# A change to a kernel

A Trainium2 kernel in raw Bass. Each change is traced through the code before it is run; then its result is given, and at the end why.

## The inputs

From the reference program:

~~~python
kernel_name = 'mk_flamingo_gated_d2_seqx_r4_8584e7'
~~~

The reference program's inputs, by name, type and shape:

~~~text
x: float32 [8, 256, 512]
ctx_2048: float32 [8, 256, 512]
g_xattn: float32 [2]
g_ffn: float32 [2]
L0_xattn_Wi: float32 [1536, 16]
L0_xattn_bi: float32 [16]
L0_xattn_Wf: float32 [1536, 16]
L0_xattn_bf: float32 [16]
L0_xattn_ln_scale: float32 [512]
L0_ffn_w1: float32 [2048, 512]
L0_ffn_w2: float32 [2048, 512]
L0_ffn_w3: float32 [512, 2048]
L1_xattn_Wq: float32 [512, 2048]
L1_xattn_Wk: float32 [512, 512]
L1_xattn_Wv: float32 [512, 512]
L1_xattn_Wo: float32 [2048, 512]
L1_xattn_q_norm_w: float32 [128]
L1_xattn_k_norm_w: float32 [128]
L1_ffn_pweight: float32 [512, 512, 4]
L1_ffn_nweight: float32 [512, 512, 4]
L1_ffn_exps: float32 [4]
L1_ffn_bexps: float32 [4]
L1_ffn_mask_weight: float32 [4]
L1_ffn_scale: float32 [1]
L1_ffn_pbias: float32 [512, 4]
L1_ffn_nbias: float32 [512, 4]
L1_ffn_biasscale: float32 [1]
~~~

## The kernel

This version passes the check below. Parts that the changes do not touch are left out, as marked.

~~~python
from contextlib import ExitStack, contextmanager
import concourse.bass as bass
from concourse import mybir
DT = mybir.dt
F32, F32R, BF16 = DT.float32, DT.float32r, DT.bfloat16
ALU = mybir.AluOpType
ACT = mybir.ActivationFunctionType
AX = mybir.AxisListType
P = 128
B, S, E = 8, 256, 512
TPB = S // P
NT = B * TPB
EC = E // P
# ... lines 14 to 19 left out
class Chain:
    def __init__(self, eng, sem):
        self.eng, self.sem, self.n, self.base = eng, sem, 0, 0
    def start(self, base):
        self.base, self.n = base, 0
    def link(self, ins):
        self.n += 1
        ins.then_inc(self.sem, 1)
        self.eng.wait_ge(self.sem, self.base + self.n)
def fence(eng, sem):
    eng.sem_inc(sem, 1)
class Core:
# ... lines 32 to 37 left out
        self.gate = self.sb(ctx, "gate", [P, 4], F32)
        self.bank = [ctx.enter_context(nc.psum_tensor(f"bank{i}", [P, 512], F32)) for i in range(8)]
    def sb(self, ctx, name, shape, dt):
        return ctx.enter_context(self.nc.sbuf_tensor(name, shape, dt))
    def sem(self, name):
        s = self.phase_ctx.enter_context(self.nc.semaphore(name))
        self.phase_sems.append(s)
        return s
    @contextmanager
    def phase(self):
        with ExitStack() as self.phase_ctx:
# ... lines 49 to 57 left out
            with self.nc.Block() as block:
                @block.gpsimd
                def _(pool):
                    for a, b in runs:
                        pool.sem_clear(range(a, b + 1))
def constants(core):
    nc, t = core.nc, core.t
    with ExitStack() as ph:
        raw = core.sb(ph, "gate_raw", [P, 4], F32)
        loaded, made, zeroed = core.sem("gate_loaded"), core.sem("const_made"), core.sem("const_zeroed")
        block = ph.enter_context(nc.Block())
        @block.sync
        def _(sp):
            sp.dma_start(raw[:, 0:2], t["g_xattn"].rearrange("(a n) -> a n", a=1).to_broadcast([P, 2])).then_inc(loaded, 16)
            sp.dma_start(raw[:, 2:4], t["g_ffn"].rearrange("(a n) -> a n", a=1).to_broadcast([P, 2])).then_inc(loaded, 16)
        @block.gpsimd
        def _(pool):
            pool.memset(core.ident[:], 0.0).then_inc(zeroed, 1)
            pool.memset(core.ident_bf[:], 0.0).then_inc(zeroed, 1)
            pool.memset(core.ones[:], 1.0)
            pool.memset(core.neg_half[:], -0.5)
            pool.wait_ge(zeroed, 2)
            for m in (core.ident, core.ident_bf):
                pool.affine_select(out=m[:], in_=m[:], compare_op=ALU.not_equal, fill=1.0,
                                   base=0, pattern=[[-1, P]], channel_multiplier=1).then_inc(made, 1)
        @block.scalar
        def _(act):
            act.wait_ge(loaded, 32)
            act.activation(core.gate[:], raw[:], ACT.Tanh).then_inc(made, 1)
NH, DH = 16, 32
VW = DH + 1
NKV, HD = 4, 128
BLK = 3 * P
# ... lines 91 to 157 stand in the diff
        w = {
            "wg_hi": sb("wg_hi", [P, 2 * EC, P], F32R), "wg_lo": sb("wg_lo", [P, 2 * EC, P], F32R),
            "wkv_hi": sb("wkv_hi", [P, 2, EC, E], F32R), "wkv_lo": sb("wkv_lo", [P, 2, EC, E], F32R),
            "b_i": sb("b_i", [P, 1]), "b_f": sb("b_f", [P, 1]),
            "w_qk": sb("w_qk", [HD, 1]), "ln_g": sb("ln_g", [P, E]),
            "sel": sb("sel", [96, NH, P], BF16), "mask": sb("mask", [P, P], BF16),
# ... lines 164 to 177 stand in the diff
        C = sb("C", [P, 2, BLK])
        h_raw = sb("h_raw", [P, 2, TPB, NH, VW])
        h_sq = sb("h_sq", [P, TPB * NH, DH])
        h_n = sb("h_n", [P, TPB * NH, DH])
        n_abs_s, n_den, n_inv, h_mu, h_ss, h_ve, h_rs = (
            sb(n, [P, TPB * NH]) for n in ("rs_abs", "den", "den_inv", "h_mu", "h_ss", "h_ve", "h_rs"))
        k_raw = sb("k_raw", [P, TPB, NKV, HD])
# ... lines 185 to 190 stand in the diff
        small = core.bank[2]
# ... lines 192 to 198 stand in the diff
        @block.sync
        def _(sp):
            def load(b):
                sp.dma_start(core.x[:, bass.ds(TPB * b, TPB), :],
                             t["x"][bass.ds(b, 1), :, :].rearrange("a (t p) e -> p (a t) e", p=P)).then_inc(s["x_in"], 16)
                sp.wait_ge(s["x_in"], 16 * (b + 1))
                fence(sp, s["sp_fence"])
                sp.wait_ge(s["tr"], 4 * b)
                sp.wait_ge(s["v_cp"], b)
                fence(sp, s["sp_fence"])
                sp.dma_start(ctx_in[:], t["ctx_2048"][bass.ds(b, 1), :, :].rearrange("a (t p) e -> p (a t) e", p=P)
                             ).then_inc(s["ctx_in"], 16)
            def store(b):
                sp.wait_ge(s["kt_ev"], 2 * (b + 1))
                sp.wait_ge(s["kv_ev"], 4 * (b + 1))
                fence(sp, s["sp_fence"])
                sp.dma_start(core.kT_d[bass.ds(b, 1), :, :].rearrange("a p n -> p (a n)"),
                             kT_out[:].rearrange("p a b -> p (a b)")).then_inc(s["store"], 16)
                sp.dma_start(core.v_d[bass.ds(b, 1), :, :].rearrange("a p n -> p (a n)"),
# ... lines 218 to 224 stand in the diff
            turn_i(0)
            with sp.Fori(1, B - 1) as i:
                turn_i(i)
            store(B - 1)
        @block.vector
        def _(dve):
            ch = Chain(dve, s["chain"])
            hc = Chain(dve, s["h_chain"])
            NCH, NHC = 11, 6
            def layer_norm(b, p):
# ... lines 235 to 238 left out
                fence(dve, s["fence"])
# ... lines 240 to 242 left out
                dve.tensor_scalar(veps[:], mv[:, :, 1], LN_EPS, None, ALU.add).then_inc(s["pool_var"], 1)
            def normalised(b, p):
                dve.wait_ge(s["pool_rstd"], b + 1)
                dve.wait_ge(s["tr"], 4 * b)
                for j in range(TPB):
                    last = dve.tensor_scalar(xln[:, j, :], core.x[:, bass.ds(TPB * b + j, 1), :].rearrange("p a e -> p (a e)"),
                                             mv[:, j, 0:1], rstd[:, j:j + 1], ALU.subtract, ALU.mult)
                last.then_inc(s["xln_rdy"], 1)
            def lo_parts(b, p, fills):
                for f in fills:
                    dve.wait_ge(s["hi"], 4 * b + f + 1)
                    hi, lo = (xT_hi, xT_lo) if f < 2 else (cT_hi, cT_lo)
                    j = f % 2
                    dve.tensor_tensor(lo[:, p, :, j * P:(j + 1) * P], ring[f % 2][:].rearrange("p (c n) -> p c n", c=EC),
                                      hi[:, p, :, j * P:(j + 1) * P].bitcast(F32), ALU.subtract).then_inc(s["lo"], 1)
            def gate_rows(b, p):
                dve.wait_ge(s["gates"], b + 1)
                ch.link(dve.tensor_scalar(f_pre[:], small[32:32 + NH, 0:S], w["b_f"][32:32 + NH, :], None, ALU.add))
                dve.scalar_tensor_tensor(out=n_abs[:], in0=f_pre[:], scalar=-1.0, in1=f_pre[:], op0=ALU.mult,
# ... lines 262 to 266 left out
                ch.link(dve.tensor_tensor_scan(F[:], w["ones_row"][:], log_f[:], 0.0, ALU.mult, ALU.add))
                ch.link(dve.scalar_tensor_tensor(out=a_row[:], in0=small[0:NH, 0:S], scalar=w["b_i"][0:NH, :], in1=F[:],
                                                 op0=ALU.add, op1=ALU.subtract))
                ch.link(dve.tensor_tensor_scan(M_row[:], a_row[:], a_row[:], -3e38, ALU.max, ALU.max))
            def gate_parts(b, p):
                dve.wait_ge(s["small_tr"], b)
                dve.tensor_copy(w["stack"][0:NH, :], a_row[:])
                dve.scalar_tensor_tensor(out=w["stack"][32:32 + NH, :], in0=M_row[:], scalar=-1.0, in1=F[:], op0=ALU.mult,
                                         op1=ALU.subtract).then_inc(s["stack_rdy"], 1)
                ch.link(dve.tensor_scalar(w["ms"][0:NH, p, :], M_row[:], -1.0, None, ALU.mult))
                ch.link(dve.scalar_tensor_tensor(out=resid1[:], in0=M_row[:], scalar=-1.0, in1=w["ms"][0:NH, p, :],
                                                 op0=ALU.mult, op1=ALU.subtract))
                ch.link(dve.tensor_copy(mid[:], resid1[:]))
                dve.tensor_copy(w["ms"][32:32 + NH, p, :], mid[:])
                dve.tensor_tensor(w["ms"][64:64 + NH, p, :], resid1[:], mid[:], ALU.subtract).then_inc(s["ms_rdy"], 1)
            def key_stats(b, p):
                dve.wait_ge(s["k_sq"], b + 1)
                ch.link(dve.tensor_reduce(k_ss[:], k_sq[:].rearrange("p t n d -> p (t n) d"), AX.X, ALU.add))
                dve.tensor_scalar(k_me[:], k_ss[:], 1.0 / HD, RMS_EPS, ALU.mult, ALU.add).then_inc(s["k_ms"], 1)
            def weighted(b, p, h):
                dve.wait_ge(s["S_mm"], NH * b + h + 1)
                dve.wait_ge(s["D_rdy"], NH * b + h + 1)
                if h >= 2:
                    dve.wait_ge(s["CV_mm"], NH * b + h - 1)
                else:
                    dve.wait_ge(s["CV_mm"], NH * b)
                dve.scalar_tensor_tensor(out=C[:, h % 2, :], in0=psS[h % 2][:, 0:BLK], scalar=DH ** -0.5, in1=D[:, h % 2, :],
                                         op0=ALU.mult, op1=ALU.mult).then_inc(s["C_rdy"], 1)
            def head_norm(b, p):
                h4 = h_raw[:, p, :, :, :].rearrange("p t h d -> p (t h) d")
                dve.wait_ge(s["h_ev"], 4 * (b + 1))
                dve.wait_ge(s["e_n"], b + 1)
                hc.link(dve.scalar_tensor_tensor(out=n_abs_s[:], in0=h4[:, :, DH], scalar=-1.0, in1=h4[:, :, DH],
                                                 op0=ALU.mult, op1=ALU.max))
                hc.link(dve.scalar_tensor_tensor(out=n_den[:], in0=n_abs_s[:], scalar=MLSTM_EPS,
                                                 in1=e_norm_eps[:, p, :, :].rearrange("p t h -> p (t h)"), op0=ALU.add, op1=ALU.max))
                hc.link(dve.reciprocal(n_inv[:], n_den[:]))
                dve.wait_ge(s["h_out"], b)
                hc.link(dve.tensor_tensor(h_n[:], h4[:, :, 0:DH], n_inv[:].unsqueeze(2).to_broadcast([P, TPB * NH, DH]),
                                          ALU.mult))
                hc.link(dve.tensor_reduce(h_mu[:], h_n[:], AX.X, ALU.add))
                dve.scalar_tensor_tensor(out=h_n[:], in0=h_mu[:].unsqueeze(2).to_broadcast([P, TPB * NH, DH]), scalar=-1.0 / DH,
                                         in1=h_n[:], op0=ALU.mult, op1=ALU.add).then_inc(s["h_cent"], 1)
            def head_var(b, p):
                dve.wait_ge(s["h_sq"], b + 1)
                hc.link(dve.tensor_reduce(h_ss[:], h_sq[:], AX.X, ALU.add))
                dve.tensor_scalar(h_ve[:], h_ss[:], 1.0 / DH, MLSTM_EPS, ALU.mult, ALU.add).then_inc(s["h_var"], 1)
            def heads(b, p, nxt, prev):
# ... lines 315 to 318 left out
                for h in range(NH):
# ... lines 320 to 335 left out
                            key_stats(nxt, 1 - p)
                    if prev is not None:
                        if h == 4:
                            head_norm(prev, 1 - p)
# ... lines 340 to 353 stand in the diff
                heads(2 * i + 2, 0, 2 * i + 3, 2 * i + 1)
            heads(0, 0, 1, None)
            turn_i(0)
            with dve.Fori(1, B // 2 - 1) as i:
# ... lines 358 to 364 left out
        def _(pool):
            def proj_a(b, p):
                pool.wait_ge(s["pool_var"], b + 1)
                pool.tensor_tensor(rstd[:], veps[:], core.neg_half[:, 0:TPB], ALU.pow).then_inc(s["pool_rstd"], 1)
            def proj_b(b, p):
                pool.wait_ge(s["kv_ev"], 4 * b + 2)
                pool.tensor_tensor(k_sq[:], k_raw[:], k_raw[:], ALU.mult).then_inc(s["k_sq"], 1)
                pool.wait_ge(s["en_rdy"], b + 1)
                fence(pool, s["pool_fence"])
                pool.tensor_scalar(e_norm_eps[:, p, :, :], e_norm[:, p, :, :], MLSTM_EPS, None, ALU.add).then_inc(s["e_n"], 1)
                pool.wait_ge(s["k_ms"], b + 1)
                pool.tensor_tensor(k_rs[:], k_me[:], core.neg_half[:, 0:TPB * NKV], ALU.pow).then_inc(s["k_rs"], 1)
                pool.wait_ge(s["k_rs"], b + 1)
                pool.wait_ge(s["kt_tr"], 2 * b)
                kf = k_hat[:].rearrange("p t n d -> p (t n) d")
                pool.tensor_tensor(kf, k_raw[:].rearrange("p t n d -> p (t n) d"),
                                   k_rs[:].unsqueeze(2).to_broadcast([P, TPB * NKV, HD]), ALU.mult).then_inc(s["k_hat"], 1)
            def head_square(b):
                pool.wait_ge(s["h_cent"], b + 1)
                pool.tensor_tensor(h_sq[:], h_n[:], h_n[:], ALU.mult).then_inc(s["h_sq"], 1)
            def epilogue(b):
                pool.wait_ge(s["h_var"], b + 1)
                pool.tensor_tensor(h_rs[:], h_ve[:], neg_half32, ALU.pow).then_inc(s["h_cent2"], 1)
                pool.wait_ge(s["h_cent2"], 3 * b + 1)
                pool.tensor_tensor(h_n[:], h_n[:], h_rs[:].unsqueeze(2).to_broadcast([P, TPB * NH, DH]), ALU.mult).then_inc(s["h_cent2"], 1)
                pool.wait_ge(s["h_cent2"], 3 * b + 2)
                hx = h_n[:].rearrange("p (t h) d -> p t (h d)", t=TPB)
                pool.tensor_tensor(hx, hx, w["ln_g"][:].unsqueeze(1).to_broadcast([P, TPB, E]), ALU.mult).then_inc(s["h_cent2"], 1)
                pool.wait_ge(s["h_cent2"], 3 * b + 3)
                xs = core.x[:, bass.ds(TPB * b, TPB), :]
                pool.tensor_tensor(xs, xs, hx, ALU.add).then_inc(s["h_out"], 1)
            s["h_cent2"] = core.sem("p1_h_scaled")
            neg_half32 = core.neg_half[:, 0:1].to_broadcast([P, TPB * NH])
            def project(b, p, prev):
                proj_a(b, p)
                if prev is not None:
                    head_square(prev)
                    epilogue(prev)
                proj_b(b, p)
# ... lines 404 to 410 stand in the diff
                turn_i(i)
            for b in (B - 2, B - 1):
                head_square(b)
                epilogue(b)
        @block.scalar
        def _(act):
            def hi_parts(b, p, fills):
                for f in fills:
                    act.wait_ge(s["tr"], 4 * b + f + 1)
                    hi = xT_hi if f < 2 else cT_hi
                    j = f % 2
                    act.activation(hi[:, p, :, j * P:(j + 1) * P], ring[f % 2][:].rearrange("p (c n) -> p c n", c=EC),
                                   ACT.Copy).then_inc(s["hi"], 1)
            def value_copy(b, p):
                act.wait_ge(s["ctx_in"], 16 * (b + 1))
                if not (isinstance(b, int) and b < 2):
                    act.wait_ge(s["CV_mm"], NH * (b - 1))
                act.activation(w["v_aug"][:, p, :, :, 0:DH], ctx_in[:].rearrange("p t (h d) -> p t h d", h=NH), ACT.Copy
                               ).then_inc(s["v_cp"], 1)
            def gate_log(b, p):
                act.wait_ge(s["g_abs"], b + 1)
                act.activation(e_abs[:], n_abs[:], ACT.Exp).then_inc(s["g_exp"], 1)
                act.wait_ge(s["g_exp"], b + 1)
                act.activation(l_abs[:], e_abs[:], ACT.Ln, bias=1.0).then_inc(s["g_ln"], 1)
            def kv_copy(b, p, fills):
                for f in fills:
                    act.wait_ge(s["kv_mm"], 4 * b + f + 1)
                    if f == 0:
                        act.wait_ge(s["k_hat"], b)
# ... lines 440 to 442 left out
                    act.activation(dst, ring[f % 2][:], ACT.Copy).then_inc(s["kv_ev"], 1)
            def small_copy(b, p):
                act.wait_ge(s["small_tr"], b + 1)
                v = small[:, 256:512].rearrange("p (t n) -> p t n", t=TPB)
                act.activation(aT[:, p, :, :], v[:, :, 0:NH], ACT.Copy).then_inc(s["small_used"], 1)
                if not (isinstance(b, int) and b < 2):
                    act.wait_ge(s["h_cent"], b - 1)
                act.activation(e_norm[:, p, :, :], v[:, :, 32:32 + NH], ACT.Exp).then_inc(s["en_rdy"], 1)
            def kT_copy(b, p, f):
# ... lines 452 to 454 left out
                act.activation(kT_out[:, :, f * P:(f + 1) * P], ring[f % 2][:].rearrange("p (n t) -> p n t", n=NKV),
                               ACT.Copy, scale=w["w_qk"][:]).then_inc(s["kt_ev"], 1)
            def decay(b, p, h):
# ... lines 458 to 464 left out
                act.activation(D[:, h % 2, 0:S], psE[h % 2][:, 0:S], ACT.Exp, bias=aT[:, p, 0, h:h + 1])
                act.activation(D[:, h % 2, S:BLK], psE[h % 2][:, S:BLK], ACT.Exp, bias=aT[:, p, 1, h:h + 1]).then_inc(s["D_rdy"], 1)
            def h_copy(b, p, g):
                act.wait_ge(s["CV_mm"], NH * b + 4 * (g + 1))
                if g == 0 and not (isinstance(b, int) and b < 2):
                    act.wait_ge(s["h_cent"], b - 1)
                act.activation(h_raw[:, p, :, 4 * g:4 * g + 4, :],
                               psH[:, 0:TPB * 4 * VW].rearrange("p (t h d) -> p t h d", t=TPB, h=4), ACT.Copy).then_inc(s["h_ev"], 1)
            def heads(b, p, nxt):
                for h in range(NH):
# ... lines 475 to 480 stand in the diff
                            hi_parts(nxt, 1 - p, (0, 1))
                        if h == 3:
                            hi_parts(nxt, 1 - p, (2, 3))
                        if h == 4:
# ... lines 485 to 491 left out
                        if h == 15:
                            kv_copy(nxt, 1 - p, (2,))
                    if h >= 5 and h % 4 == 1:
                        h_copy(b, p, h // 4 - 1)
# ... lines 496 to 503 stand in the diff
            def turn_i(i):
                heads(2 * i, 0, 2 * i + 1)
                heads(2 * i + 1, 1, 2 * i + 2)
            turn_i(0)
# ... lines 508 to 512 left out
        def _(pe):
            def turn(b, p, fills):
                for f in fills:
                    if f < 2:
                        if not (isinstance(b, int) and b == 0):
                            pe.wait_ge(s["kv_ev"], 4 * b - 1 + f)
                    else:
                        pe.wait_ge(s["lo"], 4 * b + f - 1)
# ... lines 521 to 536 left out
            def gates(b, p, first=0, end=GATE_PASSES):
                if first == 0:
                    pe.wait_ge(s["lo"], 4 * b + 4)
# ... lines 540 to 545 left out
            def kv(b, p, f, first=0, end=KV_PASSES):
                g, j = f // 2, f % 2
                if first == 0:
                    pe.wait_ge(s["lo"], 4 * b + 3 + min(f, 1))
# ... lines 550 to 563 left out
            def key_turn(b, nxt, f):
                pe.wait_ge(s["k_hat"], b + 1)
                if nxt is None:
                    pe.wait_ge(s["kv_ev"], 4 * b + 3 + f)
                else:
                    pe.wait_ge(s["lo"], 4 * nxt + 3 + f)
# ... lines 570 to 572 left out
            def scores(b, p, h):
# ... lines 574 to 577 left out
                ms = w["ms"]
                pe.matmul(e[:, 0:S], w["sel"][:, h, :], ms[:, p, :], start=True, stop=True)
                pe.matmul(e[:, 0:P], core.ident_bf[:], w["mask"][:], start=False, stop=True, skip_group_check=True)
                pe.matmul(e[:, S:BLK], w["sel"][:, h, :], ms[:, p, P:S], start=True, stop=True, skip_group_check=True)
                pe.matmul(e[:, S:BLK], core.ident_bf[:], w["mask"][:], start=False, stop=True, skip_group_check=True).then_inc(s["E_mm"], 1)
                pe.wait_ge(s["C_rdy"], NH * b + max(h - 1, 0))
                c, r = h // 4, slice(32 * (h % 4), 32 * (h % 4) + 32)
                three(q[:, 0:S], [((cT_hi[r, p, c, 0:P], cT_lo[r, p, c, 0:P]), (xT_hi[r, p, c, :], xT_lo[r, p, c, :]))])
                three(q[:, S:BLK], [((cT_hi[r, p, c, P:S], cT_lo[r, p, c, P:S]), (xT_hi[r, p, c, P:S], xT_lo[r, p, c, P:S]))]
                      ).then_inc(s["S_mm"], 1)
            def values(b, p, h):
                pe.wait_ge(s["C_rdy"], NH * b + h + 1)
                if h % 4 == 0:
                    pe.wait_ge(s["h_ev"], 4 * b + h // 4)
                o = h % 4 * VW
                va = w["v_aug"]
                pe.matmul(psH[:, o:o + VW], C[:, h % 2, 0:P], va[:, p, 0, h, :], start=True, stop=True)
                o += 4 * VW
                pe.matmul(psH[:, o:o + VW], C[:, h % 2, P:S], va[:, p, 0, h, :], start=True, stop=False)
                pe.matmul(psH[:, o:o + VW], C[:, h % 2, S:BLK], va[:, p, 1, h, :], start=False, stop=True).then_inc(s["CV_mm"], 1)
            def heads(b, p, nxt):
                pe.wait_ge(s["v_cp"], b + 1)
                for h in range(NH):
# ... lines 601 to 610 left out
                            small_turn(nxt, 1 - p)
                        for f, first, end in KV_PARTS.get(h, ()):
                            kv(nxt, 1 - p, f, first, end)
                    scores(b, p, h)
                    if h >= 1:
# ... lines 616 to 626 stand in the diff
            turn_i(0)
            with pe.Fori(1, B // 2 - 1) as i:
                turn_i(i)
            heads(B - 2, 0, B - 1)
            heads(B - 1, 1, None)
# ... lines 632 to 634 left out
PLANE_COLS = EC * E * NBITS // NT
# ... lines 636 to 638 left out
def phase2_weights(core, w1T, w3T, w_scale, plane_w):
    nc, t = core.nc, core.t
    with ExitStack() as st:
        win = [core.sb(st, f"w_in{g}", [P, FC, E], F32) for g in range(3)]
        asum, tsum = core.sb(st, "w_asum", [P, 3, 4], F32), core.sb(st, "w_tsum", [P, 3], F32)
        mean, inv = core.sb(st, "w_mean", [P, 4], F32), core.sb(st, "w_inv", [P, 4], F32)
        loaded = [[core.sem(f"p2w_loaded{g}_{q}") for q in range(4)] for g in range(3)]
        summed, summed_act, total, scaled, rounded, clipped, turned, ev_act, ev_dve, chain = (
            core.sem("p2w_" + n) for n in ("summed", "summed_act", "total", "scaled", "rounded", "clipped", "turned", "ev_act", "ev_dve", "chain"))
        block = st.enter_context(nc.Block())
        ring = core.bank[0:4]
        COLS = FC * E // 4
        junk = core.sb(st, "w_junk", [P, COLS], BF16)
        vec, cf = core.sb(st, "b_vec", [P, 5, NBITS], F32), core.sb(st, "b_cf", [P, 3, NBITS], F32)
        pb = core.sb(st, "b_pb", [P, 2, EC, NBITS], F32)
        half = core.sb(st, "b_half", [P, EC, 2], F32)
        br, ba, bs = (core.sb(st, n, [P, EC], F32) for n in ("b_br", "b_ba", "b_bs"))
        vec_in, bias_in, mask_th, small, clipped_b, signed, gb_ready, gb_out = (
            core.sem("p2w_" + n) for n in ("vec_in", "bias_in", "mask_th", "small", "bias_clip", "bias_sign", "bias_made", "bias_out"))
# ... lines 658 to 668 left out
        def _(sp):
            for i, n in enumerate(("L1_ffn_exps", "L1_ffn_bexps", "L1_ffn_mask_weight")):
                sp.dma_start(vec[:, i, :], t[n].rearrange("(a n) -> a n", a=1).to_broadcast([P, NBITS])).then_inc(vec_in, 16)
            for i, n in enumerate(("L1_ffn_scale", "L1_ffn_biasscale")):
                sp.dma_start(vec[:, 3 + i, 0:1], t[n].rearrange("(a n) -> a n", a=1).to_broadcast([P, 1])).then_inc(vec_in, 16)
            for i, n in enumerate(("L1_ffn_pbias", "L1_ffn_nbias")):
                sp.dma_start(pb[:, i, :, :], t[n].rearrange("(p c) n -> p c n", c=EC)).then_inc(bias_in, 16)
            for g, name in enumerate(("L0_ffn_w1", "L0_ffn_w2")):
                for q in range(4):
                    sp.dma_start(win[g][:, 4 * q:4 * q + 4, :], t[name].rearrange("(r p) e -> p r e", p=P)[:, 4 * q:4 * q + 4, :]
                                 ).then_inc(loaded[g][q], 16)
            for q in range(4):
                sp.dma_start(w3_view()[:, q, :], t["L0_ffn_w3"].rearrange("(r p) f -> p r f", p=P)[:, q, :]).then_inc(loaded[2][q], 16)
            sp.wait_ge(gb_ready, 1)
            sp.dma_start(core.gb_d.rearrange("(p c) -> p c", c=EC), br[:]).then_inc(gb_out, 16)
            sp.wait_ge(gb_out, 16)
        @block.gpsimd
        def _(pool):
            pc = Chain(pool, small)
            pool.wait_ge(vec_in, 80)
            pool.wait_ge(mask_th, 1)
            pc.link(pool.tensor_scalar(cf[:, 1, :], cf[:, 0, :], 1.0, 0.25, ALU.add, ALU.mult))
            pc.link(pool.tensor_tensor(cf[:, 2, :], cf[:, 1, :], vec[:, 0, :], ALU.mult))
            pc.link(pool.tensor_scalar(plane_w[:], cf[:, 2, :], vec[:, 3, 0:1], None, ALU.mult))
            pool.wait_ge(bias_in, 32)
            pc.link(pool.tensor_tensor(pb[:, 0], pb[:, 0], pb[:, 1], ALU.subtract))
            pc.link(pool.tensor_tensor(pb[:, 0], pb[:, 0], vec[:, 1, :].unsqueeze(1).to_broadcast([P, EC, NBITS]), ALU.mult))
            pc.link(pool.tensor_tensor(half[:], pb[:, 0, :, 0:2], pb[:, 0, :, 2:4], ALU.add))
            pc.link(pool.tensor_tensor(br[:], half[:, :, 0], half[:, :, 1], ALU.add))
            pool.tensor_scalar(br[:], br[:], -1.0, 1.0, ALU.max, ALU.min).then_inc(clipped_b, 1)
            pool.wait_ge(signed, 2)
            pc.link(pool.tensor_scalar(ba[:], ba[:], STEP, ROUND, ALU.mult, ALU.add))
            pc.link(pool.tensor_scalar(ba[:], ba[:], -ROUND, 1.0 / STEP, ALU.add, ALU.mult))
            pc.link(pool.tensor_tensor(ba[:], ba[:], bs[:], ALU.mult))
            pool.tensor_scalar(br[:], ba[:], vec[:, 4, 0:1], core.gate[:, 3:4], ALU.mult, ALU.mult).then_inc(gb_ready, 1)
        @block.vector
        def _(dve):
            ch = Chain(dve, chain)
            def abs_sum(g, q):
                dve.wait_ge(loaded[g][q], 16)
                ch.link(dve.tensor_reduce(asum[:, g, q:q + 1], part(g, q), AX.X, ALU.add, apply_absolute_value=True))
            for q in (0, 2):
                abs_sum(0, q)
            for g in range(3):
                dve.wait_ge(summed_act, 2 * (g + 1))
                dve.tensor_reduce(tsum[:, g:g + 1], asum[:, g, :], AX.X, ALU.add).then_inc(summed, 1)
                dve.wait_ge(total, g + 1)
                ch.link(dve.tensor_scalar(mean[:, g:g + 1], core.bank[7][:, g:g + 1], 1.0 / (FF * E), QEPS, ALU.mult, ALU.max))
                dve.reciprocal(inv[:, g:g + 1], mean[:, g:g + 1]).then_inc(scaled, 1)
                dve.tensor_scalar(w_scale[:, g:g + 1], mean[:, g:g + 1], 1.0 / QMAX, None, ALU.mult)
                for q in range(5):
                    if q < 4:
                        dve.wait_ge(rounded, 4 * g + q + 1)
                        dve.tensor_scalar(part(g, q), part(g, q), ROUND - 1.0, ROUND + 1.0, ALU.max, ALU.min).then_inc(clipped, 1)
                    if q > 0:
                        for f in range(g * FC + 4 * q - 3, g * FC + 4 * q, 2):
                            dve.wait_ge(turned, f + 1)
                            dve.tensor_scalar(*evac(f), -ROUND, None, ALU.add).then_inc(ev_dve, 1)
                    if g < 2 and q in (1, 3):
                        abs_sum(g + 1, q - 1)
        @block.scalar
        def _(act):
            def abs_sum(g, q):
                act.wait_ge(loaded[g][q], 16)
                if g or q > 1:
                    act.wait_ge(summed_act, 2 * g + q // 2)
                act.activation(junk[:], part(g, q), ACT.Abs, accum_out=asum[:, g, q:q + 1]).then_inc(summed_act, 1)
            act.wait_ge(vec_in, 80)
            act.activation(cf[:, 0, :], vec[:, 2, :], ACT.Tanh, scale=0.5).then_inc(mask_th, 1)
            act.wait_ge(clipped_b, 1)
            act.activation(ba[:], br[:], ACT.Abs).then_inc(signed, 1)
            act.activation(bs[:], br[:], ACT.Sign).then_inc(signed, 1)
            for q in (1, 3):
                abs_sum(0, q)
            for g in range(3):
                act.wait_ge(scaled, g + 1)
                for q in range(5):
                    if q < 4:
                        act.activation(part(g, q), part(g, q), ACT.Copy, scale=inv[:, g:g + 1], bias=ROUND).then_inc(rounded, 1)
                    if q > 0:
                        for f in range(g * FC + 4 * q - 4, g * FC + 4 * q, 2):
                            act.wait_ge(turned, f + 1)
                            out, src = evac(f)
                            act.activation(out, src, ACT.Copy, bias=-ROUND).then_inc(ev_act, 1)
                    if g < 2 and q in (2, 4):
                        abs_sum(g + 1, q - 1)
        @block.tensor
        def _(pe):
            for g in range(3):
                pe.wait_ge(summed, g + 1)
                pe.matmul(core.bank[7][:, g:g + 1], core.ones[:], tsum[:, g:g + 1], start=True, stop=True).then_inc(total, 1)
                for f in range(g * FC, (g + 1) * FC):
                    r = f % FC
                    if f >= 4:
                        pe.wait_ge(ev_dve if f % 2 else ev_act, (f - 4) // 2 + 1)
                    pe.wait_ge(clipped, 4 * g + r // 4 + 1)
                    for c in range(4):
                        src = win[g][:, r, c * P:(c + 1) * P] if g < 2 else w3_view()[:, r // 4, (4 * (r % 4) + c) * P:(4 * (r % 4) + c + 1) * P]
                        mm = pe.transpose(ring[f % 4][:, c * P:(c + 1) * P], src, core.ident[:])
                    mm.then_inc(turned, 1)
def phase2(core):
    nc, t = core.nc, core.t
    with ExitStack() as ph:
        sb = lambda name, shape, dt=F32: core.sb(ph, name, shape, dt)
# ... lines 773 to 777 left out
        veps, rstd, amax, ms, ms_eps, r2, m, rm, cq = (
# ... lines 779 to 796 left out
        s = {n: core.sem("p2_" + n) for n in names}
        block = ph.enter_context(nc.Block())
# ... lines 799 to 801 left out
        def _(sp):
# ... lines 803 to 833 left out
        def _(dve):
# ... lines 835 to 860 left out
            def h_sums(n, p):
                hc.start(NHC * n)
                dve.wait_ge(s["sq"], NSL * (n + 1))
                dve.tensor_reduce(hs[:], hss[:, p, :], AX.X, ALU.add).then_inc(s["hs"], 1)
# ... lines 865 to 873 left out
            def h_evac(n, f):
                dve.wait_ge(s["h_tr"], 4 * n + f + 1)
                dve.tensor_scalar(hT[:, 4 * f:4 * f + 4, :], ring[1][:].rearrange("p (c n) -> p c n", c=4), -ROUND, None,
                                  ALU.add).then_inc(s["ev_dve"], 1)
            def residual(n, p):
                dve.wait_ge(s["o_mm"], n + 1)
                dve.scalar_tensor_tensor(out=x_tile(n), in0=psO[:], scalar=out_s[:, p:p + 1], in1=x_tile(n), op0=ALU.mult,
                                         op1=ALU.add).then_inc(s["res"], 1)
# ... lines 882 to 921 left out
        def _(pool):
            pc, hc = Chain(pool, s["pool_chain"]), Chain(pool, s["pool_h_chain"])
            NPC, NHC = 5, 3
            def norm(n):
# ... lines 926 to 935 left out
                pool.tensor_tensor(xc[:], xc[:], rstd[:].to_broadcast([P, E]), ALU.mult).then_inc(s["xc"], 1)
# ... lines 937 to 953 left out
            def sum_planes(n, p):
                pool.wait_ge(s["plane_th"], n + 1)
                d = planes[:, p, 0, :]
                pool.tensor_tensor(d, d, planes[:, p, 1, :], ALU.subtract).then_inc(s["plane_chain"], 1)
# ... lines 958 to 962 left out
                pool.tensor_tensor(halves[:], dv[:, :, 0:2], dv[:, :, 2:4], ALU.add).then_inc(s["plane_sub"], 1)
                pool.wait_ge(s["plane_sub"], n + 1)
                pool.tensor_tensor(wsum[:, bass.ds(PLANE_COLS // NBITS * n, PLANE_COLS // NBITS)], halves[:, :, 0], halves[:, :, 1],
                                   ALU.add).then_inc(s["plane_sum"], 1)
# ... lines 967 to 983 left out
        def _(act):
            def y_round(n):
                act.wait_ge(s["cq"], n + 1)
                act.wait_ge(s["x_tr"], n)
                act.activation(y[:], xc[:], ACT.Copy, scale=cq[:], bias=ROUND).then_inc(s["y"], 1)
# ... lines 989 to 1006 left out
            def h_round(n, p, q):
                act.wait_ge(s["c3"], n + 1)
                v = h[:, p, q * SL:(q + 1) * SL]
                act.activation(v, v, ACT.Copy, scale=c3[:], bias=ROUND).then_inc(s["yh"], 1)
# ... lines 1011 to 1058 left out
        def _(pe):
# ... lines 1060 to 1132 left out
def phase3(core):
    nc, t = core.nc, core.t
    with ExitStack() as ph:
        sb = lambda name, shape, dt=F32: core.sb(ph, name, shape, dt)
# ... lines 1137 to 1157 left out
        s = {n: core.sem("p3_" + n) for n in names}
        block = ph.enter_context(nc.Block())
# ... lines 1160 to 1174 left out
        def _(sp):
# ... lines 1176 to 1202 left out
            for c in range(2, WPARTS):
                sp.wait_ge(s["w_lo"], c - 1)
# ... lines 1205 to 1218 left out
        def _(dve):
            ch = Chain(dve, s["chain"])
            def w_low(c):
                src, hi, lo = weight_part(c)
                dve.wait_ge(s["w_hi"], c + 1)
                dve.tensor_tensor(lo, src, hi.bitcast(F32), ALU.subtract).then_inc(s["w_lo"], 1)
            def norm(n, p):
# ... lines 1226 to 1231 left out
                dve.tensor_scalar(veps[:], mv[:, 1:2], LN_EPS, None, ALU.add).then_inc(s["veps"], 1)
            def normalised(n, p):
                dve.wait_ge(s["rstd"], n + 1)
                dve.wait_ge(s["x_tr"], n)
                dve.tensor_scalar(xln[:], x_in[:, p, :], mv[:, 0:1], rstd[:], ALU.subtract, ALU.mult).then_inc(s["xln"], 1)
            def x_low(n):
                dve.wait_ge(s["x_hi"], n + 1)
                dve.tensor_tensor(xT_lo[:], psT[:].rearrange("p (c n) -> p c n", c=EC), xT_hi[:].bitcast(F32),
                                  ALU.subtract).then_inc(s["x_lo"], 1)
            def kv_low(b, g):
                dve.wait_ge(s["kv_hi"], 2 * NKV * b + 2 * g + 1)
                dve.tensor_tensor(k_lo[:, g, :], k_in[:, g, :], k_hi[:, g, :].bitcast(F32), ALU.subtract).then_inc(s["kv_lo"], 1)
                dve.wait_ge(s["kv_hi"], 2 * NKV * b + 2 * g + 2)
                dve.tensor_tensor(v_lo[:, :, g, :], v_in[:, :, g, :], v_hi[:, :, g, :].bitcast(F32), ALU.subtract).then_inc(s["kv_lo"], 1)
            def q_stats(u, p):
                dve.wait_ge(s["q_sq"], u + 1)
                dve.tensor_reduce(q_ss[:], q_sq[:], AX.X, ALU.add).then_inc(s["q_me"], 1)
                dve.wait_ge(s["q_me"], 2 * u + 1)
                dve.tensor_scalar(q_me[:], q_ss[:], 1.0, RMS_EPS * HD, ALU.mult, ALU.add).then_inc(s["q_me"], 1)
            def q_low(u):
                dve.wait_ge(s["q_hi"], u + 1)
                dve.tensor_tensor(qT_lo[:], psT[:].rearrange("p (h n) -> p h n", h=GH), qT_hi[:].bitcast(F32),
                                  ALU.subtract).then_inc(s["q_lo"], 1)
# ... lines 1255 to 1270 left out
            def p_low(u):
                for j in range(TPB):
                    dve.wait_ge(s["p_hi"], 2 * u + j + 1)
                    dve.tensor_tensor(pT_lo[:, j, :], psP[j][:], pT_hi[:, j, :].bitcast(F32), ALU.subtract).then_inc(s["p_lo"], 1)
# ... lines 1275 to 1333 left out
        def _(pool):
# ... lines 1335 to 1378 left out
        def _(act):
            def w_high(c):
                src, hi, lo = weight_part(c)
# ... lines 1382 to 1462 left out
        def _(pe):
# ... lines 1464 to 1553 left out
def phase4(core, out):
    nc = core.nc
    with ExitStack() as ph:
        sb = lambda name, shape, dt=F32: core.sb(ph, name, shape, dt)
        NP = NT // 2
        wsum = sb("b_wsum", [P, EC, E])
        w_hi, w_lo = (sb(n, [P, EC, E], F32R) for n in ("b_w_hi", "b_w_lo"))
# ... lines 1561 to 1568 left out
        block = ph.enter_context(nc.Block())
# ... lines 1570 to 1574 left out
        def _(sp):
            def load(i):
                sp.dma_start(x[:, bass.ds(2 * i, 2), :], core.x3_d[bass.ds(2 * i, 2), :, :].rearrange("n p e -> p n e")
                             ).then_inc(s["x_in"], 16)
                sp.wait_ge(s["x_in"], 16 * (i + 1))
                fence(sp, s["fence"])
            def store(i):
                sp.wait_ge(s["y"], 2 * i + 2)
                fence(sp, s["fence"])
                sp.dma_start(out[bass.ds(2 * i, 2), :, :].rearrange("n p e -> p n e"), x[:, bass.ds(2 * i, 2), :]).then_inc(s["stored"], 16)
            sp.dma_start(flat(wsum[:]), core.wsum_d).then_inc(s["w_in"], 16)
            load(0)
            sp.dma_start(gbias[:], core.gb_d.rearrange("(a n) -> a n", a=1).to_broadcast([P, E])).then_inc(s["gb_in"], 16)
            load(1)
            load(2)
            store(0)
            with sp.Fori(1, NP - 2) as i:
                load(i + 2)
                store(i)
            for i in (NP - 2, NP - 1):
                store(i)
            sp.wait_ge(s["stored"], 16 * NP)
        @block.vector
        def _(dve):
# ... lines 1599 to 1653 left out
        def _(pool):
            def norm(i):
                pool.wait_ge(s["veps"], i + 1)
                pool.tensor_tensor(rstd[:], veps[:], core.neg_half[:, 0:2], ALU.pow).then_inc(s["rstd"], 1)
                for p in range(2):
                    n = 2 * i + p
                    pool.wait_ge(s["xln"], n + 1)
                    if isinstance(i, int) and n == 0:
                        pool.wait_ge(s["gb_in"], 16)
                    pool.tensor_tensor(tile(n), tile(n), gbias[:], ALU.add).then_inc(s["x_b"], 1)
            norm(0)
            with pool.Fori(1, NP) as i:
                norm(i)
        @block.scalar
        def _(act):
            def high(i, p):
                n = 2 * i + p
                act.wait_ge(s["tr"], n + 1)
                if not (isinstance(i, int) and i == 0):
                    act.wait_ge(s["y_mm"], n - 1)
                act.activation(xT_hi[:, p, :, :], psT[p][:].rearrange("p (c n) -> p c n", c=EC), ACT.Copy).then_inc(s["hi"], 1)
            for c in range(EC):
                act.wait_ge(s["w_tr"], c + 1)
                act.activation(w_part(w_hi, c), psW[c][:].rearrange("p (i q) -> p i q", i=EC), ACT.Copy).then_inc(s["w_hi"], 1)
            for p in range(2):
                high(0, p)
            with act.Fori(1, NP) as i:
                for p in range(2):
                    high(i, p)
        @block.tensor
        def _(pe):
# ... lines 1685 to 1719 left out
def copy_out(core, src, out):
    nc = core.nc
    with ExitStack() as ph:
        done = core.sem("x_stored")
        block = ph.enter_context(nc.Block())
        @block.sync
        def _(sp):
            sp.dma_start(out, src).then_inc(done, 16)
            sp.wait_ge(done, 16)
# ... lines 1729 to 1733 left out
        core = Core(nc, ctx, t)
        core.kT_d = nc.dram_tensor("kT_scratch", [B, P, NKV * S], F32).ap()
        core.v_d = nc.dram_tensor("v_scratch", [B, P, TPB * E], F32).ap()
        core.x_d = nc.dram_tensor("x_scratch", [NT, P, E], F32).ap()
        core.wsum_d = nc.dram_tensor("wsum_scratch", [P, EC * E], F32).ap()
        core.gb_d = nc.dram_tensor("bias_scratch", [E], F32).ap()
        core.x3_d = nc.dram_tensor("x3_scratch", [NT, P, E], F32).ap()
        core.stage = core.sb(ctx, "w_stage", [P, 2, 4 * GD], F32)
# ... lines 1742 to 1779 left out
~~~

## The check

Each version is built for the chip and then run in the instruction-level simulator with its race detector on. The run must end, and the outputs must be finite and agree with the reference within bounds. A version can fail by a data race, a semaphore race, a deadlock, NaN or inf, wrong values, a read of memory that it has not written, or a refusal by the build. The simulator fills memory that was never written with NaN and refuses most reads of bytes that still belong to an earlier tile. The race detector takes semaphore waits and drains, with what follows from them, as order. Queue order serves between TensorE's matmuls and transposes, except in the row-tile case below; on another engine it does not order a compute instruction's write after an earlier compute instruction's read, whatever the distance. It also counts as data races, when nothing orders them, two engines on one PSUM bank and 32-partition quadrant, reads included; two matmuls from different row tiles of one tiling mode into one bank and quadrant; and two Pool instructions in which different Q7 cores both read or both write the same 16 partitions, the cores being counted from each operand's start partition. A wait on an engine's compute instruction covers its earlier compute instructions. Most reads of SBUF or PSUM bytes last written under another tensor's name are refused, padding included.

## Change 1, to the kernel above

~~~diff
--- before.py
+++ after.py
@@ -91,67 +91,7 @@
 MLSTM_EPS = 1e-6
 RMS_EPS = 1e-6
 NEG = -1e30
-def phase1_setup(core, ph, w):
-    nc, t = core.nc, core.t
-    with ExitStack() as st:
-        wg = core.sb(st, "wg_in", [P, 3 * EC, 2, NH], F32)
-        wgp = core.sb(st, "wg_pad", [P, 2 * EC, P], F32)
-        wkv = core.sb(st, "wkv_in", [P, 2, EC, E], F32)
-        nw = core.sb(st, "norm_w_in", [HD, 2], F32)
-        lnw = core.sb(st, "ln_w_in", [P, E], F32)
-        gl, kl, bl, nl = (core.sem(f"p1_{n}") for n in ("wg_loaded", "wkv_loaded", "bias_loaded", "norm_loaded"))
-        zeroed, padded, hi_done, lo_done, made = (core.sem(f"p1w_{n}") for n in ("zeroed", "padded", "hi", "lo", "made"))
-        block = st.enter_context(nc.Block())
-        @block.sync
-        def _(sp):
-            for g, name in enumerate(("L0_xattn_Wi", "L0_xattn_Wf")):
-                sp.dma_start(wg[:, :, g, :], t[name].rearrange("(c p) n -> p c n", p=P)).then_inc(gl, 16)
-            for g, name in enumerate(("L1_xattn_Wk", "L1_xattn_Wv")):
-                sp.dma_start(wkv[:, g, :, :], t[name].rearrange("(c p) n -> p c n", p=P)).then_inc(kl, 16)
-            sp.dma_start(w["b_i"][0:NH, :], t["L0_xattn_bi"].rearrange("(n a) -> n a", a=1)).then_inc(bl, 16)
-            sp.dma_start(w["b_f"][32:32 + NH, :], t["L0_xattn_bf"].rearrange("(n a) -> n a", a=1)).then_inc(bl, 16)
-            for g, name in enumerate(("L1_xattn_q_norm_w", "L1_xattn_k_norm_w")):
-                sp.dma_start(nw[:, g:g + 1], t[name].rearrange("(n a) -> n a", a=1)).then_inc(nl, 16)
-            sp.dma_start(lnw[:], t["L0_xattn_ln_scale"].rearrange("(a n) -> a n", a=1).to_broadcast([P, E])).then_inc(nl, 16)
-            sp.wait_ge(bl, 32)
-        @block.gpsimd
-        def _(pool):
-            pool.memset(wgp[:], 0.0).then_inc(zeroed, 1)
-            pool.memset(w["sel"][:], 0.0).then_inc(zeroed, 1)
-            pool.memset(w["mask"][:], 0.0).then_inc(zeroed, 1)
-            pool.memset(w["ms"][:], 0.0)
-            pool.memset(w["stack"][:], 0.0)
-            pool.memset(w["ones_row"][:], 1.0)
-            pool.memset(w["v_aug"][:], 1.0)
-            pool.wait_ge(zeroed, 3)
-            for j in range(3):
-                pool.affine_select(out=w["sel"][:], in_=w["sel"][:], compare_op=ALU.not_equal, fill=1.0,
-                                   base=-32 * j, pattern=[[-1, NH], [0, P]], channel_multiplier=1).then_inc(made, 1)
-                pool.wait_ge(made, j + 1)
-            pool.affine_select(out=w["mask"][:], in_=w["mask"][:], compare_op=ALU.is_ge, fill=NEG,
-                               base=0, pattern=[[1, P]], channel_multiplier=-1).then_inc(made, 1)
-        @block.vector
-        def _(dve):
-            dve.wait_ge(gl, 32)
-            dve.wait_ge(zeroed, 1)
-            wgq = wgp[:].rearrange("p c (g n) -> p c g n", n=32)
-            dve.tensor_copy(wgq[:, 0:EC, 0:2, 0:NH], wg[:, 0:EC, :, :]).then_inc(padded, 1)
-            dve.tensor_tensor(wgq[:, EC:2 * EC, 0:2, 0:NH], wg[:, EC:2 * EC, :, :], wg[:, 2 * EC:3 * EC, :, :],
-                              ALU.add).then_inc(padded, 1)
-            dve.wait_ge(hi_done, 1)
-            dve.tensor_tensor(w["wg_lo"][:], wgp[:], w["wg_hi"][:].bitcast(F32), ALU.subtract).then_inc(lo_done, 1)
-            dve.wait_ge(hi_done, 2)
-            dve.tensor_tensor(w["wkv_lo"][:], wkv[:], w["wkv_hi"][:].bitcast(F32), ALU.subtract).then_inc(lo_done, 1)
-            dve.wait_ge(nl, 48)
-            dve.tensor_tensor(w["w_qk"][:], nw[:, 0:1], nw[:, 1:2], ALU.mult).then_inc(lo_done, 1)
-            dve.tensor_scalar(w["ln_g"][:], lnw[:], core.gate[:, 0:1], None, ALU.mult).then_inc(lo_done, 1)
-        @block.scalar
-        def _(act):
-            act.wait_ge(padded, 2)
-            act.activation(w["wg_hi"][:], wgp[:], ACT.Copy).then_inc(hi_done, 1)
-            act.wait_ge(kl, 32)
-            act.activation(w["wkv_hi"][:], wkv[:], ACT.Copy).then_inc(hi_done, 1)
-def phase1(core, last_store=None):
+def phase1(core):
     nc, t = core.nc, core.t
     with ExitStack() as ph:
         sb = lambda name, shape, dt=F32: core.sb(ph, name, shape, dt)
@@ -164,14 +104,13 @@
             "ms": sb("ms", [96, 2, S], BF16), "stack": sb("stack", [P, S]),
             "ones_row": sb("ones_row", [NH, S]), "v_aug": sb("v_aug", [P, 2, TPB, NH, VW]),
         }
-        phase1_setup(core, ph, w)
         ctx_in = sb("ctx_in", [P, TPB, E])
         xln = sb("xln", [P, TPB, E])
         stats, mv = sb("stats", [P, TPB, 6]), sb("mv", [P, TPB, 2])
         veps, rstd = sb("veps", [P, TPB]), sb("rstd", [P, TPB])
         xT_hi, xT_lo, cT_hi, cT_lo = (sb(n, [P, 2, EC, S], F32R) for n in ("xT_hi", "xT_lo", "cT_hi", "cT_lo"))
-        f_pre, n_abs, e_abs, l_abs, log_f, F, a_row, M_row, resid1, resid2 = (
-            sb(n, [NH, S]) for n in ("f_pre", "n_abs", "e_abs", "l_abs", "log_f", "F_cum", "a_row", "M_row", "resid1", "resid2"))
+        f_pre, n_abs, e_abs, l_abs, log_f, F, a_row, M_row, resid1 = (
+            sb(n, [NH, S]) for n in ("f_pre", "n_abs", "e_abs", "l_abs", "log_f", "F_cum", "a_row", "M_row", "resid1"))
         mid = sb("mid", [NH, S], BF16)
         aT, e_norm, e_norm_eps = (sb(n, [P, 2, TPB, NH]) for n in ("aT", "e_norm", "e_norm_eps"))
         D = sb("D", [P, 2, BLK])
@@ -185,6 +124,10 @@
         k_sq = sb("k_sq", [P, TPB, NKV, HD])
         k_hat = sb("k_hat", [P, TPB, NKV, HD])
         k_ss, k_me, k_rs = (sb(n, [P, TPB * NKV]) for n in ("k_ss", "k_me", "k_rs"))
+        wkv_in = core.stage[:].rearrange("p g (c n) -> p g c n", c=EC)
+        wg_pad = k_sq[:].rearrange("p t n d -> p (t n) d")
+        wg_in = k_hat[:].rearrange("p t n d -> p (t n d)")[:, 0:6 * EC * NH].rearrange("p (c g n) -> p c g n", g=2, n=NH)
+        norm_w = sb("norm_w_in", [HD, 2])
         kT_out = sb("kT_out", [P, NKV, S])
         v_out = sb("v_out", [P, TPB, E])
         ring = core.bank[0:2]
@@ -192,7 +135,7 @@
         psE, psS, psH = core.bank[3:5], core.bank[5:7], core.bank[7]
         names = ("x_in ctx_in st chain pool_var pool_rstd xln_rdy tr hi lo gates g_abs g_exp g_ln ms_rdy stack_rdy "
                  "small_tr small_used en_rdy v_cp kv_mm kv_ev k_sq k_ms k_rs k_hat kt_tr kt_ev store E_mm D_rdy S_mm C_rdy "
-                 "CV_mm h_ev h_chain h_cent h_sq h_var h_out e_n fence pool_fence sp_fence").split()
+                 "wg_in wkv_in b_in norm_w_in zeroed sel_chain made padded w_hi w_lo w_vec CV_mm h_ev h_chain h_cent h_sq h_var h_out e_n fence pool_fence sp_fence").split()
         s = {n: core.sem("p1_" + n) for n in names}
         block = ph.enter_context(nc.Block())
         FILLS = 10
@@ -218,7 +161,17 @@
                              v_out[:].rearrange("p a b -> p (a b)")).then_inc(s["store"], 16)
                 sp.wait_ge(s["store"], 32 * (b + 1))
                 fence(sp, s["sp_fence"])
+            for g, name in enumerate(("L0_xattn_Wi", "L0_xattn_Wf")):
+                sp.dma_start(wg_in[:, :, g, :], t[name].rearrange("(c p) n -> p c n", p=P)).then_inc(s["wg_in"], 16)
+            sp.dma_start(w["b_i"][0:NH, :], t["L0_xattn_bi"].rearrange("(n a) -> n a", a=1)).then_inc(s["b_in"], 16)
+            sp.dma_start(w["b_f"][32:32 + NH, :], t["L0_xattn_bf"].rearrange("(n a) -> n a", a=1)).then_inc(s["b_in"], 16)
             load(0)
+            for g, name in enumerate(("L1_xattn_Wk", "L1_xattn_Wv")):
+                sp.dma_start(wkv_in[:, g, :, :], t[name].rearrange("(c p) n -> p c n", p=P)).then_inc(s["wkv_in"], 16)
+            for g, name in enumerate(("L1_xattn_q_norm_w", "L1_xattn_k_norm_w")):
+                sp.dma_start(norm_w[:, g:g + 1], t[name].rearrange("(n a) -> n a", a=1)).then_inc(s["norm_w_in"], 16)
+            sp.dma_start(w["ln_g"][:], t["L0_xattn_ln_scale"].rearrange("(a n) -> a n", a=1).to_broadcast([P, E])
+                         ).then_inc(s["norm_w_in"], 16)
             def turn_i(i):
                 load(i + 1)
                 store(i)
@@ -340,14 +293,35 @@
                         if h == 5:
                             head_var(prev, 1 - p)
                     weighted(b, p, h)
+            def gate_weights():
+                dve.wait_ge(s["wg_in"], 32)
+                dve.wait_ge(s["zeroed"], 1)
+                wgq = wg_pad.rearrange("p c (g n) -> p c g n", n=32)
+                dve.tensor_copy(wgq[:, 0:EC, 0:2, 0:NH], wg_in[:, 0:EC, :, :]).then_inc(s["padded"], 1)
+                dve.tensor_tensor(wgq[:, EC:2 * EC, 0:2, 0:NH], wg_in[:, EC:2 * EC, :, :], wg_in[:, 2 * EC:3 * EC, :, :],
+                                  ALU.add).then_inc(s["padded"], 1)
+                dve.wait_ge(s["w_hi"], 1)
+                dve.tensor_tensor(w["wg_lo"][:], wg_pad, w["wg_hi"][:].bitcast(F32), ALU.subtract).then_inc(s["w_lo"], 1)
+            def kv_weights():
+                for g in range(2):
+                    dve.wait_ge(s["w_hi"], 2 + g)
+                    dve.tensor_tensor(w["wkv_lo"][:, g], wkv_in[:, g], w["wkv_hi"][:, g].bitcast(F32), ALU.subtract
+                                      ).then_inc(s["w_lo"], 1)
+            def vectors():
+                dve.wait_ge(s["norm_w_in"], 48)
+                dve.tensor_tensor(w["w_qk"][:], norm_w[:, 0:1], norm_w[:, 1:2], ALU.mult).then_inc(s["w_vec"], 1)
+                dve.tensor_scalar(w["ln_g"][:], w["ln_g"][:], core.gate[:, 0:1], None, ALU.mult).then_inc(s["w_vec"], 1)
             ch.start(0)
+            gate_weights()
             layer_norm(0, 0)
             normalised(0, 0)
             lo_parts(0, 0, range(4))
             gate_rows(0, 0)
             gate_scans(0, 0)
             gate_parts(0, 0)
+            kv_weights()
             key_stats(0, 0)
+            vectors()
             assert ch.n == NCH, ch.n
             def turn_i(i):
                 heads(2 * i + 1, 1, 2 * i + 2, 2 * i)
@@ -404,7 +378,24 @@
             def turn_i(i):
                 project(2 * i + 2, 0, 2 * i)
                 project(2 * i + 3, 1, 2 * i + 1)
-            project(0, 0, None)
+            pool.memset(wg_pad, 0.0).then_inc(s["zeroed"], 1)
+            pool.memset(w["stack"][:], 0.0)
+            pool.memset(w["ones_row"][:], 1.0)
+            pool.memset(w["v_aug"][:], 1.0).then_inc(s["zeroed"], 1)
+            proj_a(0, 0)
+            pool.memset(w["sel"][:], 0.0).then_inc(s["zeroed"], 1)
+            pool.memset(w["mask"][:], 0.0).then_inc(s["zeroed"], 1)
+            pool.memset(w["ms"][:], 0.0).then_inc(s["zeroed"], 1)
+            pool.wait_ge(s["zeroed"], 5)
+            for j in range(3):
+                pool.affine_select(out=w["sel"][:], in_=w["sel"][:], compare_op=ALU.not_equal, fill=1.0,
+                                   base=-32 * j, pattern=[[-1, NH], [0, P]], channel_multiplier=1).then_inc(s["made"], 1)
+                pool.wait_ge(s["made"], j + 1)
+            pool.affine_select(out=w["mask"][:], in_=w["mask"][:], compare_op=ALU.is_ge, fill=NEG,
+                               base=0, pattern=[[1, P]], channel_multiplier=-1).then_inc(s["made"], 1)
+            pool.wait_ge(s["w_lo"], 1)
+            proj_b(0, 0)
+            pool.wait_ge(s["w_vec"], 2)
             project(1, 1, None)
             turn_i(0)
             with pool.Fori(1, B // 2 - 1) as i:
@@ -475,6 +466,8 @@
                     if h == 2:
                         kv_copy(b, p, (3,))
                     if h in (5, 6):
+                        if isinstance(b, int) and b == 0:
+                            act.wait_ge(s["w_vec"], 1)
                         kT_copy(b, p, h - 5)
                     if nxt is not None:
                         if h == 2:
@@ -496,8 +489,14 @@
                     decay(b, p, h)
                 h_copy(b, p, 3)
             act.preload_act_table_set("natural_log_exp_and_others")
+            act.wait_ge(s["padded"], 2)
+            act.activation(w["wg_hi"][:], wg_pad, ACT.Copy).then_inc(s["w_hi"], 1)
             hi_parts(0, 0, range(4))
+            act.wait_ge(s["zeroed"], 2)
             value_copy(0, 0)
+            act.wait_ge(s["wkv_in"], 32)
+            for g in range(2):
+                act.activation(w["wkv_hi"][:, g], wkv_in[:, g], ACT.Copy).then_inc(s["w_hi"], 1)
             gate_log(0, 0)
             kv_copy(0, 0, range(3))
             small_copy(0, 0)
@@ -616,11 +615,14 @@
                         values(b, p, h - 1)
                 values(b, p, NH - 1)
             turn(0, 0, range(4))
+            pe.wait_ge(s["w_lo"], 1)
             gates(0, 0)
+            pe.wait_ge(s["w_lo"], 3)
             for f in range(3):
                 kv(0, 0, f)
             kv(0, 0, 3, 0, 4)
             small_turn(0, 0)
+            pe.wait_ge(s["made"], 4)
             def turn_i(i):
                 heads(2 * i, 0, 2 * i + 1)
                 heads(2 * i + 1, 1, 2 * i + 2)
~~~

### Trace

1. Hunks in order.
- `phase1_setup` goes, with its own Block and semaphores; `last_store` leaves the `phase1` signature.
- `resid2` goes.
- Views: `wkv_in` on `core.stage`, `wg_pad` on `k_sq`, `wg_in` on the first 384 elements of `k_hat`; new buffer `norm_w`.
- Names: twelve semaphores are added: `wg_in wkv_in b_in norm_w_in zeroed sel_chain made padded w_hi w_lo w_vec` and their kin in one string.
- SP: weight and bias DMAs around `load(0)`.
- DVE: `gate_weights`, `kv_weights`, `vectors` in the prologue.
- Pool: memsets and affine_selects in the prologue around `proj_a(0, 0)` and `proj_b(0, 0)`.
- ACT: a `w_vec` wait at `kT_copy`, then `wg_hi`, a `zeroed` wait and `wkv_hi`.
- PE: waits `w_lo` 1, `w_lo` 3, `made` 4.

Correction of the count: the string adds eleven names, not twelve.

2. Waits that left with the removed block. It held `sp.wait_ge(bl, 32)`, `pool.wait_ge(zeroed, 3)`, `pool.wait_ge(made, j + 1)`, the DVE waits on `gl`, `zeroed`, `hi_done`, `nl`, the ACT waits on `padded` and `kl`, and the end of its Block, which separated all setup writes from phase 1's readers. Every setup write now needs its own edge to its first reader or next writer.

3. Views. `wg_in` flattens `k_hat` to [P, 1024], takes 6·4·16 = 384 and splits as c=12, g=2, n=16; the DMA of `(c p) n` with 12 chunks fits. `wg_pad` is [P, 8, 128] and 2·EC = 8. `wgq` with n=32 gives g=4, and `0:2, 0:NH` fits. Each view keeps the underlying tensor's name. The `stage` view needs GD = 512, and its definition is not printed; other users of `stage` are also unprinted, so no claim rests on it.

4. Is `wg_pad` overwritten by `k_sq` too early? Pool runs `pool.wait_ge(s["w_lo"], 1)` before `proj_b(0, 0)`. `w_lo` 1 comes from the `wg_lo` subtract, which waited `w_hi` 1, so the ACT read is also finished. The `wg_in` reads are earlier DVE instructions and are covered by the same wait. This closes for both `k_sq` and `k_hat`.

5. `gate_weights`: DMA counts 2·16 = 32 match `wait_ge(s["wg_in"], 32)`. `zeroed` 1 is the `wg_pad` memset, the first Pool instruction. ACT waits `padded` 2, and DVE waits `w_hi` 1 before reading its own padded writes. Ordered.

6. `v_aug`: the second `zeroed` increment sits on `pool.memset(w["v_aug"][:], 1.0)`, and ACT has `act.wait_ge(s["zeroed"], 2)` before `value_copy(0, 0)`. Ordered.

7. `stack` and `ones_row`: are the Pool memsets ordered before DVE's `gate_parts` and `gate_scans`? They precede `proj_a(0, 0)`, whose `pool_rstd` increment DVE awaits in `normalised(0, 0)`: `dve.wait_ge(s["pool_rstd"], b + 1)`. That wait covers Pool's earlier instructions.

8. `ms`: is its memset ordered in the same way? `pool.memset(w["ms"][:], 0.0).then_inc(s["zeroed"], 1)` is issued after `proj_a(0, 0)`, so `pool_rstd` = 1 says nothing about it. It brings `zeroed` to 5. DVE's only wait on `zeroed` is for 1. The writer on the other side is `gate_parts(0, 0)`: `ch.link(dve.tensor_scalar(w["ms"][0:NH, p, :], M_row[:], -1.0, None, ALU.mult))`, then rows 32 to 47 and 64 to 79.

Waits of DVE on other engines between `pool_rstd` 1 and that write: `tr` 0, `hi` 1 to 4 (ACT), `gates` 1 (PE), `small_tr` 0, and the middle of the scans, where five lines are left out. Those unprinted lines are unchanged, so they cannot name `zeroed` or `made`, which are new keys.

Can an indirect edge exist? ACT had waited only `zeroed` 2. PE's first wait on a later Pool product is `made` 4, after `small_tr`; `gates(0, 0)` precedes it. DVE's first dependence on Pool after the memset is `k_sq` in `key_stats(0, 0)`, which follows `gate_parts`. So Pool's write of all 96 partitions of `ms` and DVE's writes of the same bytes are ordered by nothing. The architecture page of the Trainium skill says engines synchronise only through semaphores. This is a write against a write on one buffer, hence a data race. If the memset were late, it would also wipe the rows.

9. `b_i` and `b_f`: two SP DMAs increment `s["b_in"]`. No changed line waits on it, and unchanged lines cannot, since the key is new. `gate_rows(0, 0)` reads `w["b_f"][32:32 + NH, :]` after `gates` 1, and `gate_scans(0, 0)` reads `w["b_i"]` later. Does SP's `sp.wait_ge(s["x_in"], 16)` for the later x load help? The DMA page of the Trainium skill states that completion is not FIFO per issuing engine, so a later DMA's full count says nothing about an earlier one. The bias writes and the DVE reads are therefore unordered: a second data race.

10. `ln_g` and `w_qk`: `vectors` waits `norm_w_in` 48 = 3·16. Pool waits `w_vec` 2 before `project(1, 1, None)`, and the `epilogue` calls come later. ACT waits `w_vec` 1 before `kT_copy` at b = 0. Closed.

11. `sel` and `mask`: Pool waits `zeroed` 5, chains through `made` 1 to 3, and PE waits `made` 4 before `turn_i(0)`. Closed.

12. `wkv`: ACT waits `wkv_in` 32, DVE waits `w_hi` 2 and 3, and PE waits `w_lo` 3 before `kv`. Closed.

13. Deadlock? DVE `gate_weights` needs only the DMA, Pool's first memset and ACT's first instruction. Pool's `proj_a` then gets `pool_var`. PE `gates` gets `lo` 4 and `w_lo` 1. ACT reaches `gate_log` after `wkv_hi`, which needs only DMA. DVE `kv_weights` frees `kv`; `kv_ev`, `en_rdy` and `k_ms` from DVE's `key_stats` let `proj_b` finish, and `vectors` frees Pool. No cycle. NCH = 11 still holds, as the new functions contain no `ch.link`.

14. Weighing: the run proceeds, with operands legal on their engines. The earliest unordered pair is the bias DMA against `gate_rows`; next comes the `ms` memset against `gate_parts`. Neither depends on an unseen line or on schedule. In a likely timing both writes land early and values would be right, so the detector, rather than the comparison, should be what stops it: a data race.

Verdict before the run: it fails with a data race (chance of passing: 3 in 100).

### Result

The version failed with a data race.

~~~text
RaceCondition: Single-core race (core 0)
WRITE(ms) without proper synchronization with prior op WRITE(ms) which is Pool instruction #20, but this WRITE is only synchronized with Pool instructions through #17.
Prior Instruction I-1218 :  PL Memset out=[dt.bfloat16@ms_set:[[512, 96], [1, 512]]] mode=Const constant=0  update:S[p1_zeroed]++1
Current Instruction I-233 : DVE TensorScalarPtr out=[dt.bfloat16@ms_set:[[512, 16], [1, 256]]] in=[dt.float32@M_row_set:[[256, 16], [1, 256]], -1] op0=AluOpType.mult reverse0=False op1=AluOpType.bypass reverse1=False apply_transpose=False is_tensor_scalar_addr=False is_scalar_tensor_tensor=False is_tensor_tensor_scan=False negate_second_output=False  update:S[p1_chain]++1
~~~

## Trying a fix

Step 8. Pool #20 is the `ms` memset over 96 partitions; #17 is the `pow` of `proj_a(0, 0)`, before the `sel` and `mask` memsets. The 16-row DVE write comes from `gate_parts(0, 0)` and needs `zeroed` 5. Step 9's bias reads, absent from the message, need `b_in` 32.

~~~diff
--- before.py
+++ after.py
@@ -317,6 +317,8 @@
             normalised(0, 0)
             lo_parts(0, 0, range(4))
+            dve.wait_ge(s["b_in"], 32)
             gate_rows(0, 0)
             gate_scans(0, 0)
+            dve.wait_ge(s["zeroed"], 5)
             gate_parts(0, 0)
             kv_weights()
~~~

Pool's five `zeroed` increments end at the `ms` memset, and two bias DMAs give `b_in` 32, so both counts are exact. Pool reaches the memset once `pool_var` lets `proj_a(0, 0)` run, which DVE has already signalled; no cycle arises. The waits are outside `ch.link`, so NCH stays 11. The remaining risk is a later race that this one hid, perhaps in the use of `core.stage`, whose other users are unprinted. Chance of passing: 86 in 100.

The patched version passed the check.

The pass confirms `dve.wait_ge(s["zeroed"], 5)`: the patch cures the reported race. It does not prove the `b_in` wait, which was not tested alone. The sentence before the run that the bias reads "need `b_in` 32" goes too far: whether DVE's wait for the x load already orders them rests on left-out lines. The patched version was not run on a chip. The change stays whole. What it gives up is small: the `stack` writes in `gate_parts(0, 0)` now also wait, although only the `ms` writes after them need this edge.

## Why change 1 failed

The deciding rule is in the Trainium skill's architecture page: engines synchronise only through semaphores, and unsynchronised access to the same memory is a hazard. In the kernel before the change the memset stood in `phase1_setup`, inside its own Block, which ended before phase 1's Block began. A chip has no order here either; a late memset would zero DVE's rows. How often it would be late is not run.

The trace in hindsight. Step 8 decided it.

Step 14's "The earliest unordered pair is the bias DMA against `gate_rows`" is not borne out as a forecast of what is reported first: DVE reads `b_f` and `b_i` before it writes `ms`, yet the run stopped at `ms`.

Step 9 is right that nothing waits on `b_in`, but its rule, that a later DMA's full count "says nothing about an earlier one", is too wide. The DMA page of the Trainium skill says it of a later DMA on one DMA engine after one on 16. It also says that each engine's increment lands only after that engine's earlier writes, and the x load, with 128 partitions outermost, uses all 16 engines. A wait that rests on `x_in` 16 may therefore cover the bias writes. DVE's wait for x would stand in the left-out lines of `layer_norm`, so "a second data race" is not shown, and step 14's "Neither depends on an unseen line" is false for the bias pair. The run raised nothing on those reads.

Step 14's "both writes land early" is a guess, not run. Step 13's freedom from deadlock is borne out by the patched version, which ran to its end.

To carry over. When setup from a separate Block is merged into the main one, list for each setup write the first access to its bytes by each engine, the writing engine included. Check that a wait, direct or through another engine, or on a compute write's own engine an explicit drain, orders that access after the write: for a memset, a wait that rests on an increment on the memset itself or on a later Pool compute instruction or drain, not on an earlier Pool instruction.
